# A change to a kernel

A Trainium2 kernel in raw Bass for eight cores. Each change is traced through the code before it is run; then its result is given, and at the end why.

## The inputs

The reference program's inputs, by name, type and shape, before any split over the cores:

~~~text
x: float32 [16, 1024, 256]
adj: float32 [16, 1024, 1024]
nodemask: int32 [16, 1024]
L0_gnn_W: float32 [256, 256]
L0_gnn_a1: float32 [256]
L0_gnn_a2: float32 [256]
L0_gnn_g1: float32 [1024]
L0_gnn_b1: float32 [1024]
L0_gnn_g2: float32 [1024]
L0_gnn_b2: float32 [1024]
L0_gnn_g3: float32 [256]
L0_gnn_b3: float32 [256]
L1_gnn_eps: float32 [1]
L1_gnn_W1: float32 [256, 512]
L1_gnn_b1: float32 [512]
L1_gnn_W2: float32 [512, 256]
L1_gnn_b2: float32 [256]
L2_gnn_W: float32 [256, 256]
L3_gnn_weight: float32 [256, 256]
L3_gnn_bias: float32 [256]
~~~

## The kernel

This version passes the check below. Parts that the changes do not touch are left out, as marked.

~~~python
import math
from contextlib import ExitStack
import concourse.bass as bass
from concourse import mybir
ACT = mybir.ActivationFunctionType
ALU = mybir.AluOpType
F32 = mybir.dt.float32
F16 = mybir.dt.float16
BF16 = mybir.dt.bfloat16
I32 = mybir.dt.int32
AX = mybir.AxisListType.X
P = 128
# ... lines 13 to 21 left out
        self.B, self.N, self.D = x.shape
        self.H = w1.shape[1]
        self.T = self.N // P
# ... lines 25 to 27 left out
def after(e, sem, value):
    if value > 0:
        e.wait_ge(sem, value)
# ... lines 31 to 34 left out
def row_stats_end(e, n, T, D, st, small, sums, ve, sems):
# ... lines 36 to 38 left out
    e.tensor_tensor(small[:, 0, :], st[:, :, 1], st[:, :, 4], ALU.subtract).then_inc(ln_small, 1)
# ... lines 40 to 46 left out
def split(e, hi, lo, src, copied, done):
    e.tensor_copy(hi, src).then_inc(copied[0], 1)
    e.wait_ge(copied[0], copied[1])
    e.tensor_tensor(lo, src, hi, ALU.subtract).then_inc(done, 1)
def split_view(wh, T):
    return wh[:].rearrange("p t d -> p (t d)").bitcast(F16).rearrange("p (t c d) -> p t c d", t=T, c=2)
def nodes_block(nc, S, x, wt, w, a12, keep, wh_dram, wh_stored):
    B, N, D, T, KD = S.B, S.N, S.D, S.T, S.KD
    XS, BANKS, G = 4, 3, S.T // 2
# ... lines 56 to 58 left out
    with ExitStack() as ctx:
        sb = lambda name, shape, dt: ctx.enter_context(nc.sbuf_tensor(name, shape, dt))
        ps = lambda name, shape, dt: ctx.enter_context(nc.psum_tensor(name, shape, dt))
        sem = lambda name: ctx.enter_context(nc.semaphore(name))
        xin = [sb(f"a_xin{k}", [P, T, D], F32) for k in range(XS)]
        wt32, w32, a32 = sb("a_wt32", [P, KD, D], F32), sb("a_w32", [P, KD, D], F32), sb("a_a32", [P, KD, 2], F32)
        wt_hi, wt_lo = sb("a_wt_hi", [P, KD, D], F16), sb("a_wt_lo", [P, KD, D], F16)
        u32, u_parts = sb("a_u32", [P, KD, 2], F32), sb("a_u_parts", [P, KD, 4], F16)
# ... lines 67 to 71 left out
        hth = [sb(f"a_hth{q}", [P, KD, N], F16) for q in range(2)]
        htl = [sb(f"a_htl{q}", [P, KD, N], F16) for q in range(2)]
# ... lines 74 to 96 left out
        ident, ident16 = keep["ident"], keep["ident16"]
# ... lines 98 to 122 left out
        def _(e):
            e.memset(ident[:], 0.0).then_inc(consts, 1)
            e.wait_ge(consts, 1)
            e.affine_select(out=ident[:], in_=ident[:], compare_op=ALU.not_equal, fill=1.0,
# ... lines 127 to 130 left out
            e.tensor_copy(ident16[:], ident[:]).then_inc(consts, 1)
            e.wait_ge(consts, 5)
            for b in range(B):
                e.wait_ge(ln_var, b + 1)
                after(e, h_ready, (b - 1) * T)
                e.tensor_tensor(rstd[:, b % 2, :], ve[:], keep["minus_half"][:, 0:T], ALU.pow).then_inc(ln_rstd, 1)
        @block.vector
        def _(e):
            def shifts(b):
                e.wait_ge(ln_rstd, b + 1)
                after(e, h_ready, (b - 1) * T)
                e.scalar_tensor_tensor(shift[:, b % 2, :], sums[:], -0.5, rstd[:, b % 2, :],
                                       ALU.mult, ALU.mult).then_inc(ln_shift, 1)
            def turned_low(b, k):
                e.wait_ge(hth_ready, b * 2 + k + 1)
                e.tensor_tensor(htl[b % 2][:, :, nodes(k)], turned[k][:], hth[b % 2][:, :, nodes(k)],
                                ALU.subtract).then_inc(htl_ready, 1)
# ... lines 148 to 150 left out
            def wh_low(b, g):
                e.wait_ge(high_done, b * len(LOW) + LOW.index(g) + 1)
                if b == 0:
                    e.sem_inc(low_done, 1)
                    return
                parts, whole = tiles_of(whs, b, g, True)
                e.tensor_tensor(parts[:, :, 1, :], whole, parts[:, :, 0, :], ALU.subtract).then_inc(low_done, 1)
# ... lines 158 to 181 left out
        def _(e):
            def h_values(b, tiles):
                if tiles[0] == 0:
                    e.wait_ge(ln_shift, b + 1)
                    after(e, h_turned, b * 2)
# ... lines 187 to 189 left out
            def turned_high(b, k):
                e.wait_ge(h_turned, b * 2 + k + 1)
                if b >= 2 and k == 0:
                    e.wait_ge(wh_done, (b - 1) * G)
                    after(e, ef_graphs, b - 1)
                e.activation(hth[b % 2][:, :, nodes(k)], turned[k][:], ACT.Copy).then_inc(hth_ready, 1)
            def take(b, g):
# ... lines 197 to 199 left out
                if g in PLAIN:
                    plain, whole = tiles_of(wh, b, g, False)
                    e.activation(plain, whole, ACT.Copy).then_inc(plain_done, 1)
                if g in LOW:
                    parts, whole = tiles_of(whs if b else wh, b, g, True)
                    e.activation(parts[:, :, 0, :] if b else parts, whole, ACT.Copy).then_inc(high_done, 1)
# ... lines 206 to 216 left out
        def _(e):
# ... lines 218 to 224 left out
            def turn(b, k):
                e.wait_ge(h_ready, (b + 1) * T)
                after(e, htl_ready, (b - 1) * 2 + k + 1)
                for t in range(T // 2):
                    for d in range(KD):
                        mm = e.transpose(turned[k][:, d, t * P:(t + 1) * P], h[:, k * T // 2 + t, d * P:(d + 1) * P], ident[:])
                mm.then_inc(h_turned, 1)
            def products(dst, parts):
                for n, (ht, part) in enumerate(parts):
                    mm = e.matmul(dst[:, 0:part.shape[-1]], ht, part, start=(n == 0), stop=(n == len(parts) - 1), skip_group_check=True)
# ... lines 235 to 241 left out
            def wh_pairs(b, gs):
                for g in gs:
                    if b * G + g >= BANKS:
                        after_pair(e, *divmod(b * G + g - BANKS, G))
                    for t in (g, g + G):
                        hi, lo = (part[b % 2][:, :, t * P:(t + 1) * P] for part in (hth, htl))
                        mm = products(bank_of(b, g)[:, t // G, :], [part for k in range(KD) for part in (
                            (hi[:, k, :], wt_hi[:, k, :]), (hi[:, k, :], wt_lo[:, k, :]), (lo[:, k, :], wt_hi[:, k, :]))])
                    mm.then_inc(wh_done, 1)
            for k in range(2):
                turn(0, k)
            e.wait_ge(w_lo_done, 2)
            for b in range(B):
# ... lines 255 to 258 left out
                if b + 1 < B:
                    for k in range(2):
                        turn(b + 1, k)
# ... lines 262 to 267 left out
def tables_block(nc, S, vecs, keep, ahead, first_logits, wh_stored, wh_dram, e_dram, tau_dram, adj_t):
    B, N, T = S.B, S.N, S.T
    TAUS, RING, MOM = 3, 3, 8
    SIGNED = range(1, T, 3)
    COMPARED = tuple(t for t in range(T) if t not in SIGNED)
    with ExitStack() as ctx:
        sb = lambda name, shape, dt: ctx.enter_context(nc.sbuf_tensor(name, shape, dt))
        ps = lambda name, shape, dt: ctx.enter_context(nc.psum_tensor(name, shape, dt))
        sem = lambda name: ctx.enter_context(nc.semaphore(name))
# ... lines 277 to 285 left out
        var1, ve1, r1, A, absA, sgA, nsgA, neg, cut, base, Er, Vr, t1, t2, t3, t4, ve2, r2, A2, C2, mean2, k8, a0 = (
# ... lines 287 to 296 left out
        above = sb("b_above", [P, RING, N], BF16)
        signs = sb("b_signs", [P, RING, N], BF16)
# ... lines 299 to 329 left out
        ecol, fcol, ident, ones = keep["ecol"], keep["fcol"], keep["ident"], keep["ones"]
# ... lines 331 to 366 left out
        def _(e):
# ... lines 368 to 372 left out
            e.transpose(pt[:, 0:P], e_by_graph[:].rearrange("p b t -> p (b t)"), ident[:]).then_inc(e_turned, 1)
            e.wait_ge(tau_ready, 1)
            e.transpose(ptau[:, 0:P], tau_by_graph[:].rearrange("p b t -> p (b t)"), ident[:]).then_inc(tau_turned, 1)
            e.wait_ge(ends_ready, 1)
            e.transpose(pends[0:2, 0:P], ends[:], ident[:]).then_inc(ends_turned, 1)
# ... lines 378 to 380 left out
            for b in range(B):
                for t in range(T):
# ... lines 383 to 390 left out
                    for j in range(T):
                        mm = e.matmul(pms[:, b, j, 0:7], chosen[:, n % RING, j * P:(j + 1) * P], mom[:, t, b, 0:7],
# ... lines 393 to 398 left out
            e.transpose(pends[0:2 * B, P:2 * P], tops[:].rearrange("p c b -> p (c b)"), ident[:]).then_inc(tops_turned, 1)
# ... lines 400 to 402 left out
        def _(e):
            for b in range(B):
                e.wait_ge(tau_loaded[b % TAUS], (b // TAUS + 1) * 16)
                for k, t in enumerate(SIGNED):
                    n = b * len(SIGNED) + k
                    after(e, signs_used, n - RING + 1)
                    e.activation(signs[:, n % RING, :], tb[b % TAUS][:], ACT.Sign, bias=ecol[:, t, b:b + 1],
                                 scale=-1.0).then_inc(signs_done, 1)
            e.wait_ge(ahead["e_loaded"][0], 16)
            e.activation(p_e[:], ahead["eb"][0][:], ACT.Copy).then_inc(e_placed, 1)
# ... lines 413 to 416 left out
        def _(e):
# ... lines 418 to 429 left out
            need(put(e.tensor_tensor(fd[:], fcol[:], wide(fbar[:]), ALU.subtract)))
# ... lines 431 to 472 left out
            for (k, c, src), part in zip(srcs, parts):
                need(part)
                lefts.append(put(e.tensor_tensor(left[:, c], src, cell(k), ALU.subtract)))
# ... lines 476 to 495 left out
            for (k, c, src), part in zip(srcs, parts):
                need(part)
                lefts.append(put(e.tensor_tensor(left[:, 2 + c], left[:, c], cell(k + 1), ALU.subtract)))
# ... lines 499 to 511 left out
            e.tensor_scalar(end_diag[:], ident[0:2, 0:2], end[:], None, ALU.mult).then_inc(end_diag_ready, 1)
            need(put(e.tensor_scalar(cut, b1, 0.0, None, ALU.max)))
            need(shifted)
            put(e.tensor_tensor(D[:], C[:], wide(cut), ALU.subtract))
            below = put(e.tensor_tensor(t1, b1, cut, ALU.subtract))
# ... lines 517 to 531 left out
            need(put(e.tensor_tensor(span[:], ends[:, 0:1], ends[:, 1:2], ALU.subtract)))
# ... lines 533 to 540 left out
            for b in range(B):
                e.wait_ge(tau_loaded[b % TAUS], (b // TAUS + 1) * 16)
                for k, t in enumerate(COMPARED):
                    m = b * len(COMPARED) + k
                    after(e, above_used, m - RING + 1)
                    e.tensor_scalar(above[:, m % RING, :], tb[b % TAUS][:], ecol[:, t, b:b + 1], None,
# ... lines 547 to 575 left out
            need(put(e.tensor_tensor(t1, t1, cut, ALU.mult)))
            first = put(e.tensor_tensor(t2, above_all[:, 1, :], t1, ALU.subtract))
            second = put(e.tensor_tensor(t3, t1, cut, ALU.mult))
# ... lines 579 to 583 left out
            mean_relu = put(e.tensor_tensor(Er, t2, cut, ALU.add))
            squares = put(e.tensor_tensor(t1, t2, t2, ALU.mult))
            need(mean_relu)
            spread = put(e.tensor_tensor(t4, Er, b1, ALU.subtract))
            need(squares)
            relu_variance = put(e.scalar_tensor_tensor(Vr, t3, 1.0 / BN, t1, ALU.mult, ALU.subtract))
# ... lines 590 to 603 left out
            need(put(e.tensor_tensor(C2, b2, C2, ALU.subtract)))
# ... lines 605 to 619 left out
            e.tensor_scalar(top_diag[:], ident[0:2 * B, 0:2 * B], top[:], None, ALU.mult).then_inc(top_diag_ready, 1)
            e.wait_ge(tops_done, 1)
            need(put(e.tensor_copy(tops[:].rearrange("p c b -> p (c b)"), pm[:, 3 * B:5 * B])))
            need(put(e.tensor_tensor(slope[:], tops[:, 0, :], tops[:, 1, :], ALU.subtract)))
# ... lines 624 to 627 left out
            need(put(e.tensor_tensor(level[:], tops[:, 0, :], level[:], ALU.subtract)))
            levels = put(e.tensor_scalar(level[:], level[:], -LIFT, None, ALU.add))
            need(turns)
            e.tensor_tensor(al[:], wide(t1), u, ALU.subtract).then_inc(rises_ready, 1)
            need(levels)
            put(e.tensor_tensor(shift[:], w, per_graph(level[:]), ALU.subtract))
# ... lines 634 to 640 left out
def attend_loads(e, S, ahead, wh_dram, e_dram, adj_t):
    eb, wh, adjr = ahead["eb"], ahead["wh"], ahead["adjr"]
# ... lines 643 to 646 left out
    def load_adj(g):
        b, t = g // S.T, g % S.T
        e.dma_start(adjr[:, g % ADJ, :], adj_t[b, t * P:(t + 1) * P, :]).then_inc(ahead["adj_loaded"][g % ADJ], 16)
    return load_e, load_wh, load_adj
def attend_block(nc, S, keep, ahead, first_logits, wh_dram, e_dram, z_dram, g3b3, early, x, adj_t, weights):
    B, N, D, T, KD, OWN = S.B, S.N, S.D, S.T, S.KD, S.OWN
# ... lines 653 to 657 left out
    with ExitStack() as ctx:
        sb = lambda name, shape, dt: ctx.enter_context(nc.sbuf_tensor(name, shape, dt))
        ps = lambda name, shape, dt: ctx.enter_context(nc.psum_tensor(name, shape, dt))
        sem = lambda name: ctx.enter_context(nc.semaphore(name))
        ident, ones = keep["ident"], keep["ones"]
        rA, rC, sg, al, shift = (keep[k] for k in ("rA", "rC", "sg", "al", "shift"))
        eb, wh, adjr = ahead["eb"], ahead["wh"], ahead["adjr"]
# ... lines 665 to 669 left out
        pth = sb("c_pth", [P, 2, N], F16)
        ptl = sb("c_ptl", [P, 2, N], F16)
# ... lines 672 to 708 left out
        def _(e):
            load_e, load_wh, load_adj = attend_loads(e, S, ahead, wh_dram, e_dram, adj_t)
            e.dma_start(g3b3_sb[:], g3b3.rearrange("p (c k) -> p c k", c=2)).then_inc(const_loaded, 16)
            def spread_inverse(b):
# ... lines 713 to 715 left out
                after(e, norm_done, KD * b)
# ... lines 717 to 740 left out
        def add_prob(e, b, t):
            g = b * T + t
            e.wait_ge(exp_done, g + 1)
            after(e, acc_done, summed(g) - 1)
            if t == 1:
                after(e, sum_done, b - 1)
# ... lines 747 to 765 left out
        def _(e):
            def products(b, t):
# ... lines 768 to 776 left out
                for o in range(KD):
                    if t == 0:
                        after(e, u_taken, (b - 1) * KD + o + 1)
                    own = slice(o * P, (o + 1) * P)
                    if is_split(g):
                        s = splits(g) % 2
                        terms = [(whs[b % 2][:, t, w, own], p[:, s, half(h)], h)
                                 for w, ps_ in ((0, (pth, ptl)), (1, (pth,))) for p in ps_ for h in range(2)]
# ... lines 785 to 793 left out
            def sums(b):
# ... lines 795 to 797 left out
                after(e, rinv_done, b)
# ... lines 799 to 801 left out
            def turn_inverse(b):
# ... lines 803 to 805 left out
                if b == B - 1:
                    e.wait_ge(y_done, TILES)
                    for k in range(T):
                        mm = e.matmul(p_e[:, k * P:(k + 1) * P], rinv[:, k:k + 1].to_broadcast([P, P]), ident[:], start=True, stop=True)
                    mm.then_inc(last_spread, 1)
                    return
                after(e, rows_ready, b)
                e.transpose(p_zt[0:T, 0:P], rinv[:], ident[:]).then_inc(rinv_turned, 1)
# ... lines 814 to 844 left out
        def _(e):
            def relu(b, t):
# ... lines 847 to 851 left out
                after(e, exp_done, g - YR + 1)
                e.activation(y[:, g % YR, :], eb[b % 2][:], ACT.Relu, bias=rC[:, t, b:b + 1],
                             scale=rA[:, t:t + 1]).then_inc(relu_done, 1)
            def place_e(b):
# ... lines 856 to 858 left out
                after(e, y_done, b * T)
                e.activation(p_e[:], eb[b % 2][:], ACT.Copy).then_inc(e_placed, 1)
# ... lines 861 to 870 left out
            def high(b, t):
                if not 1 <= b < B:
                    return
                g = b * T + t
                s = splits(g)
                e.wait_ge(mask_done, g + 1)
                if s >= 2:
                    e.wait_ge(pv_done, split_tile(s - 2) + 1)
                e.activation(pth[:, s % 2, :], masked[:, g % MR, :], ACT.Copy).then_inc(pth_done, 1)
            def squares(b, o):
# ... lines 881 to 886 left out
                after(e, square_done, n - 1)
                e.activation(unread[:, n % 2, :], u_of(b)[:, o, :], ACT.Square, bias=minus_centre[:, o:o + 1],
                             accum_out=square3[:, o, b - 1:b]).then_inc(square_done, 1)
            def take(b, o):
                if b == B - 1 and o == 0:
                    e.wait_ge(last_spread, 1)
                    e.wait_ge(norm_done, KD * b)
                    e.activation(rinv_all[:], p_e[:], ACT.Copy).then_inc(last_taken, 1)
                if not 0 <= b < B - 1:
                    return
                if o == 0:
                    e.wait_ge(u_first, b + 1)
                    if b >= 2:
                        after(e, square_done, (b - 2) * KD)
                else:
                    e.wait_ge(pv_done, (b + 1) * T)
                e.activation(u_of(b)[:, o, :], p_u[:, o, :], ACT.Copy).then_inc(u_taken, 1)
# ... lines 904 to 926 left out
            high(1, 1)
# ... lines 928 to 946 left out
            for i in range(4, B + LAG):
                exp(i - 2, 3)
                take(i - 3, 0)
                high(i - 2, 1)
# ... lines 951 to 970 left out
        def _(e):
# ... lines 972 to 979 left out
            def mask(b, t):
# ... lines 981 to 989 left out
                e.tensor_tensor(masked[:, g % MR, :], prob[:, g % PR, :], adjr[:, g % ADJ, :], ALU.mult).then_inc(mask_done, 1)
# ... lines 991 to 993 left out
            def low(b, t):
                if not 1 <= b < B:
                    return
                g = b * T + t
                s = splits(g)
                e.wait_ge(pth_done, s + 1)
                if s >= 2:
                    e.wait_ge(pv_done, split_tile(s - 2) + 1)
                e.tensor_tensor(ptl[:, s % 2, :], masked[:, g % MR, :], pth[:, s % 2, :], ALU.subtract).then_inc(ptl_done, 1)
            def invert(b):
# ... lines 1004 to 1006 left out
                after(e, rinv_turned, b)
                e.reciprocal(rinv[:], p_z[:, 0:T]).then_inc(rinv_done, 1)
            def inverse_rows(b):
# ... lines 1010 to 1012 left out
                after(e, rows_stored, 16 * b)
# ... lines 1014 to 1068 left out
            low(1, 1)
# ... lines 1070 to 1094 left out
            low(2, 1)
            mask(2, 3)
            for i in range(3, B + LAG):
# ... lines 1098 to 1120 left out
                low(i, 1)
# ... lines 1122 to 1135 left out
            link(e.scalar_tensor_tensor(ve3, variance, 1.0 / B, ve3, ALU.mult, ALU.subtract))
# ... lines 1137 to 1148 left out
            e.tensor_tensor(shift3, g3b3_sb[:, 1, :], moved, ALU.subtract)
            e.tensor_tensor(shift3_up, shift3_up, moved, ALU.subtract)
FIN_VAR = 10
def layers_block(nc, S, x, adj, adj_t, mask, b1c, b2r, b3r, eps, keep, ahead, early, out):
    B, N, D, T, KD, H, KH = S.OWN, S.N, S.D, S.T, S.KD, S.H, S.KH
    assert B == 2
    BANKS = 4
    RING = 3
    ups = lambda q: [("up", q, g) for g in range(2)]
    order = ups(0) + ups(1)
    COVER, COVER_AT = (("mlp", 1, 1), ("pv", 0, T - 1)), 3
    turned_in = lambda layer, q: [("hi%d" % layer, q, 0), ("lo%d" % layer, q, 0)]
# ... lines 1161 to 1166 left out
    for q in range(2):
        order += [("int", q, d) for d in range(KD)]
        for s in range(T + 3):
            order += [("sim", q, s)] if s < T else []
            order += [COVER[q]] if s == COVER_AT else []
            order += [("turn", q, s - 2)] if 2 <= s <= T + 1 else []
            order += turned_in(*((2, 1), (3, 0))[q]) if s == T + 1 else []
            order += [("pv", q, s - 3)] if s >= 3 and ("pv", q, s - 3) not in COVER else []
# ... lines 1175 to 1179 left out
    with ExitStack() as ctx:
        sb = lambda name, shape, dt: ctx.enter_context(nc.sbuf_tensor(name, shape, dt))
        ps = lambda name, shape, dt: ctx.enter_context(nc.psum_tensor(name, shape, dt))
        sem = lambda name: ctx.enter_context(nc.semaphore(name))
        ident, ident16, norm3 = keep["ident"], keep["ident16"], keep["norm3"]
# ... lines 1185 to 1187 left out
        hh, hl = two("hh", [P, T, D], F16), two("hl", [P, T, D], F16)
        hth = [ahead["wh"][1][:].rearrange("p t d -> p (t d)").bitcast(F16).rearrange("p (q k n) -> p q k n", q=2, k=KD)[:, q] for q in range(2)]
        htl = [ahead["eb"][q][:].bitcast(F16).rearrange("p (k n) -> p k n", k=KD) for q in range(2)]
        zx = early["zx"]
        zparts = [zx[q][:].rearrange("p t d -> p (t d)").bitcast(F16).rearrange("p (c k n) -> p c k n", c=2, k=KD) for q in range(2)]
        zh, zl = [v[:, 0] for v in zparts], [v[:, 1] for v in zparts]
        hidh, hidl = two("hidh", [P, KH, N], F16), two("hidl", [P, KH, N], F16)
        in_f32 = lambda buf: buf[:].rearrange("p f n -> p (f n)").bitcast(F32).rearrange("p (k n) -> p k n", k=KD)
        elu, up = [in_f32(hidh[q]) for q in range(2)], [in_f32(hidl[q]) for q in range(2)]
        suph = [hidh[q][:].rearrange("p f n -> p (f n)")[:, 0:T * D].rearrange("p (t d) -> p t d", t=T) for q in range(2)]
        supl = [hidl[q][:].rearrange("p f n -> p (f n)")[:, 0:T * D].rearrange("p (t d) -> p t d", t=T) for q in range(2)]
        kept, neg = two("kept", [P, N], BF16), two("neg", [P, N], BF16)
        maski = sb("d_maski", [P, N], I32)
        z, tmp = (own[q][:].rearrange("p k n -> p (k n)").rearrange("p (t d) -> p t d", t=T) for q in range(2))
        hid32 = tmp.rearrange("p t d -> p (t d)").rearrange("p (a n) -> p a n", a=2)
        adjr = ahead["adjr"]
# ... lines 1204 to 1209 stand in the diff
        w3h, w3l = sb("d_w3h", [P, KD, D], F16), sb("d_w3l", [P, KD, D], F16)
        b1 = sb("d_b1", [P, KH], F32)
        bias = sb("d_bias", [P, 2, D], F32)
        wide_bias = lambda n: bias[:, n, :].unsqueeze(1).to_broadcast([P, T, D])
        eps1 = sb("d_eps1", [P, 1], F32)
        diah, dial = sb("d_diah", [P, P], F16), sb("d_dial", [P, P], F16)
        st, small, sums = sb("d_st", [P, T, 6], F32), sb("d_small", [P, 4, T], F32), sb("d_sums", [P, T], F32)
        ve, rstd, shift = (sb(f"d_{n}", [P, T], F32) for n in ("ve", "rstd", "shift"))
        rowmax, negmax = sb("d_rowmax", [P, 2], F32), sb("d_negmax", [P, 2], F32)
        rowsum, rinv = sb("d_rowsum", [P, 4], F32), sb("d_rinv", [P, 4], F32)
        bank = [ps(f"d_bank{k}", [P, N], F32) for k in range(BANKS)]
        dia32 = keep["C"][:].rearrange("p t b -> p (t b)")
        w_hi, w_lo, setup = sem("d_w_hi"), sem("d_w_lo"), sem("d_setup")
        consts_loaded, bias_added = sem("d_consts_loaded"), sem("d_bias_added")
        norm_exp, norm_up, elu_up = sem("d_norm_exp"), sem("d_norm_up"), sem("d_elu_up")
        x_moved = sem("d_x_moved")
        adjt_loaded = [[sem(f"d_adjt_loaded{q}{h}") for h in range(2)] for q in range(2)]
        row_loaded = [sem(f"d_row_loaded{k}") for k in range(RING)]
        row_kept = sem("d_row_kept")
        mask_loaded, neg_ready, kept_ready = sem("d_mask_loaded"), sem("d_neg_ready"), sem("d_kept_ready")
        ln_stats, ln_small, ln_var = sem("d_ln_stats"), sem("d_ln_small"), sem("d_ln_var")
        ln_rstd, ln_shift = sem("d_ln_rstd"), sem("d_ln_shift")
        h_ready, hh_ready, hl_ready = sem("d_h_ready"), sem("d_hh_ready"), sem("d_hl_ready")
        bank_full, bank_free = sem("d_bank_full"), sem("d_bank_free")
        hi_done = sem("d_hi_done")
        first_ends, first_var, first_rstd, first_shift, first_hh = (
# ... lines 1236 to 1241 stand in the diff
        highs = [key for key in order if key[0] in ("agg", "hi2", "int", "turn", "hi3", "sup")]
        full = lambda key: place[key] + 1
        free = lambda key: place[key] + 1 + BANKS
        hi = lambda key: highs.index(key) + 1
        tile = lambda key: bank[place[key] % BANKS]
        ln = lambda layer, q: 2 * (layer - 1) + q
        sims = lambda q, s: q * T + s
        @block.sync
        def _(e):
            for dst, src in ((b1[:], b1c), (eps1[:], eps.partition_broadcast(P)), (bias[:, 0, :], b2r[0].partition_broadcast(P)),
                             (bias[:, 1, :], b3r[0].partition_broadcast(P))):
                e.dma_start(dst, src).then_inc(consts_loaded, 16)
            def load_row(g):
                q, s = g // T, g % T
                e.dma_start(adjr[:, g % RING, :], adj[q, s * P:(s + 1) * P, :]).then_inc(row_loaded[g % RING], 16)
            for g in range(RING):
                load_row(g)
# ... lines 1259 to 1268 stand in the diff
                    e.wait_ge(bank_free, free(("out", q, g)))
                    e.dma_start(result[:, part, :], xs[q][:, part, :]).then_inc(stored, 16)
            e.wait_ge(stored, 16 * 4)
        @block.gpsimd
        def _(e):
            def load_adjt(q, h, tiles):
                part = slice(h * (N // 2), (h + 1) * (N // 2))
                rows = adj_t[q].rearrange("(t p) n -> p t n", p=P)
                e.dma_start(adjt[q][:, tiles, part], rows[:, tiles, part]).then_inc(adjt_loaded[q][h], 16)
            def rstds(n):
                e.wait_ge(ln_var, n + 1)
                after(e, h_ready, n * T)
                e.tensor_tensor(rstd[:], ve[:], keep["minus_half"][:, 0:T], ALU.pow).then_inc(ln_rstd, 1)
            def add_bias3(q):
                e.wait_ge(h_ready, (ln(3, q) + 1) * T)
                e.tensor_tensor(xs[q][:], xs[q][:], wide_bias(1), ALU.add).then_inc(bias_added, 1)
            def mask_rows(q, first, past):
                e.wait_ge(kept_ready, q + 1)
                for s in range(first, past):
                    g = q * T + s
                    e.wait_ge(row_loaded[g % RING], 16 * (g // RING + 1))
                    row = adjr[:, g % RING, :]
# ... lines 1291 to 1310 left out
        def _(e):
            def into(key):
                e.wait_ge(bank_free, place[key] + 1)
                return tile(key)
            def products(dst, parts, last):
                for n, (a, m) in enumerate(parts):
                    mm = e.matmul(dst, a, m, start=(n == 0), stop=(n == len(parts) - 1))
                if last:
                    mm.then_inc(bank_full, 1)
            def add_products(dst, parts, first=False, last=False):
                for n, (a, m) in enumerate(parts):
                    mm = e.matmul(dst, a, m, start=(first and n == 0), stop=(last and n == len(parts) - 1), skip_group_check=True)
                return mm
            halves = [slice(h * 512, (h + 1) * 512) for h in range(N // 512)]
            cut = lambda n: slice(n * P, (n + 1) * P)
            def by_columns(keys, parts, ready):
                for step in range(2):
                    e.wait_ge(*ready[step])
                    for key in keys:
                        dst = tile(key) if step else into(key)
                        for half in halves:
                            mm = add_products(dst[:, half], parts(key, step, half), first=(step == 0), last=(step == 1))
                        if step == 1:
                            mm.then_inc(bank_full, 1)
            def by_rows(keys, parts, ready):
                per_bank = 512 // D
                for step in range(2):
                    e.wait_ge(*ready[step]) if ready[step] else None
                    for key in keys:
                        dst = tile(key) if step else into(key)
                        for t in range(T // 2):
                            mm = add_products(dst[:, t * D:(t + 1) * D], parts(key, step, key[2] * T // 2 + t),
                                              first=(step == 0 and t % per_bank == 0), last=(step == 1))
                        if step == 1:
                            mm.then_inc(bank_full, 1)
            def first_ups():
                for g in range(2):
                    dst = into(("up", 0, g))
                    for k in range(KD):
                        e.wait_ge(elu_up, KD * g + k + 1)
                        for t in range(T // 2):
                            mm = e.transpose(dst[:, t * D + k * P:t * D + (k + 1) * P], elu[0][:, k, cut(g * T // 2 + t)], ident[:])
                    mm.then_inc(bank_full, 1)
            def ups(q):
                for k in range(KD):
                    e.wait_ge(elu_up, 2 * KD + k + 1)
                    for g in range(2):
                        dst = tile(("up", q, g)) if k else into(("up", q, g))
                        for t in range(T // 2):
                            mm = e.transpose(dst[:, t * D + k * P:t * D + (k + 1) * P], elu[q][:, k, cut(g * T // 2 + t)], ident[:])
                        if k == KD - 1:
                            mm.then_inc(bank_full, 1)
            def turns(q, layer):
                for name, src, ready in (("hi", hh[q], hh_ready), ("lo", hl[q], hl_ready)):
                    dst = into((f"{name}{layer}", q, 0))
                    dst = dst[:].bitcast(F16).rearrange("p (k n) -> p k n", k=KD)
                    e.wait_ge(ready, ln(layer, q) + 1)
                    for k in range(KD):
                        for t in range(T):
                            mm = e.transpose(dst[:, k, cut(t)], src[:, t, cut(k)], ident16[:])
                    mm.then_inc(bank_full, 1)
            def mlp(key, step, t):
                fs = (KH - 1,) if step else range(KH - 1)
# ... lines 1374 to 1379 stand in the diff
            def aggregate_first():
                rows = [into(("agg", 0, d)) for d in range(KD)]
                for g in range(2):
                    e.wait_ge(first_hh, g + 1)
                    for d in range(KD):
                        for h, half in enumerate(halves):
                            if g == 0 and d == 0:
                                e.wait_ge(adjt_loaded[0][h], 16)
                            for t in range(g * T // 2, (g + 1) * T // 2):
                                e.matmul(rows[d][:, half], hh[0][:, t, cut(d)], adjt[0][:, t, half], skip_group_check=True,
                                         start=(t == 0), stop=False)
                ups(1)
                e.wait_ge(setup, 4)
                for d in range(KD):
                    for t in range(T):
                        for dia in (diah, dial):
                            e.matmul(rows[d][:, cut(t)], hh[0][:, t, cut(d)], dia[:], start=False, stop=False, skip_group_check=True)
                e.wait_ge(hl_ready, ln(1, 0) + 1)
                for d in range(KD):
                    for h, half in enumerate(halves):
                        for t in range(T):
                            e.matmul(rows[d][:, half], hl[0][:, t, cut(d)], adjt[0][:, t, half], skip_group_check=True,
                                     start=False, stop=False)
                    for t in range(T):
                        mm = e.matmul(rows[d][:, cut(t)], hl[0][:, t, cut(d)], diah[:], start=False, stop=(t % (T // 2) == T // 2 - 1),
                                      skip_group_check=True)
                    mm.then_inc(bank_full, 1)
            def layer1(q):
                if q == 0:
                    aggregate_first()
                for d in range(KD if q else 0):
                    key = ("agg", q, d)
                    dst = into(key)
                    for a, ready, dias in ((hh[q], hh_ready, (diah, dial)), (hl[q], hl_ready, (diah,))):
                        if d == 0:
                            e.wait_ge(ready, ln(1, q) + 1)
                        for h, half in enumerate(halves):
                            if d == 0 and a is hh[q]:
                                e.wait_ge(adjt_loaded[q][h], 16)
                            for t in range(T):
                                mm = e.matmul(dst[:, half], a[:, t, cut(d)], adjt[q][:, t, half], skip_group_check=True,
                                              start=(t == 0 and a is hh[q]), stop=False)
                            for t in range(h * T // 2, (h + 1) * T // 2):
                                for dia in dias:
                                    mm = e.matmul(dst[:, cut(t)], a[:, t, cut(d)], dia[:], start=False,
                                                  stop=(a is hl[q] and t == (h + 1) * T // 2 - 1), skip_group_check=True)
                    mm.then_inc(bank_full, 1)
                e.wait_ge(w_lo, 1)
                def hid(key, step, half):
                    return [(w[:, step, cut(key[2])], m[q][:, step, half]) for w, m in ((w1h, zh), (w1l, zh), (w1h, zl))]
                by_columns([("hid", q, f) for f in range(2)], hid,
                           [(bank_free, free(("agg", q, 0))), (bank_free, free(("agg", q, 1)))])
                for f in range(2, KH):
                    key = ("hid", q, f)
                    dst = into(key)
                    for h, half in enumerate(halves):
                        products(dst[:, half], hid(key, 0, half) + hid(key, 1, half), h == len(halves) - 1)
# ... lines 1437 to 1439 left out
                by_rows([("mlp", q, 0)], mlp, [(bank_free, free(("hid", q, KH - 2))), (bank_free, free(("hid", q, KH - 1)))])
                if q == 0:
                    by_rows([("mlp", 0, 1)], mlp, [None, None])
            def layer2(q):
                e.wait_ge(bank_free, free(("lo2", q, 0)))
                e.wait_ge(w_lo, 3)
                for d in range(KD):
                    dst = into(("int", q, d))
                    for h, half in enumerate(halves):
                        products(dst[:, half], [(w[:, k, cut(d)], m[q][:, k, half]) for k in range(KD)
                                                for w, m in ((wlh, hth), (wlh, htl), (wll, hth))], h == len(halves) - 1)
                def sim(key, step, half):
                    return [(a[q][:, step, cut(key[2])], m[q][:, step, half])
                            for a, m in ((zh, hth), (zh, htl), (zl, hth))]
                by_columns([("sim", q, s) for s in range(2)], sim,
                           [(bank_free, free(("int", q, 0))), (bank_free, free(("int", q, 1)))])
                for s in range(2, T + 3):
                    if s < T:
                        key = ("sim", q, s)
                        dst = into(key)
                        for h, half in enumerate(halves):
                            products(dst[:, half], sim(key, 0, half) + sim(key, 1, half), h == len(halves) - 1)
                    if s == COVER_AT and q == 0:
                        by_rows([COVER[0]], mlp, [None, None])
                    elif s == COVER_AT:
# ... lines 1465 to 1474 stand in the diff
                    if s >= 3 and ("pv", q, s - 3) not in COVER:
                        values(q, s - 3)
            def layer3(q):
                e.wait_ge(bank_free, free(("lo3", q, 0)))
                e.wait_ge(w_lo, 4)
                for g in range(2):
                    dst = into(("sup", q, g))
                    for t in range(T // 2):
                        products(dst[:, t * D:(t + 1) * D],
                                 [(a[q][:, k, cut(g * T // 2 + t)], w[:, k, :]) for k in range(KD)
                                  for a, w in ((hth, w3h), (hth, w3l), (htl, w3h))], t == T // 2 - 1)
                def outs(key, step, t):
                    return [(adjt[q][:, m, cut(t)], sp[:, m, :]) for m in range(step * T // 2, (step + 1) * T // 2)
                            for sp in (suph[q], supl[q])]
                by_rows([("out", q, 0)], outs, [(bank_free, free(("sup", q, 0))), (bank_free, free(("sup", q, 1)))])
# ... lines 1490 to 1497 left out
        def _(e):
# ... lines 1499 to 1523 left out
            def h_high(layer, q):
                n = ln(layer, q)
                e.wait_ge(h_ready, n * T + T)
                e.activation(hh[q][:], h32[layer, q], ACT.Copy).then_inc(hh_ready, 1)
            def high(key, dst, src):
                e.wait_ge(bank_full, full(key))
                e.activation(dst, src, ACT.Copy).then_inc(hi_done, 1)
            def turned(q, layer):
                key = (f"hi{layer}", q, 0)
                high(key, hth[q], tile(key)[:].bitcast(F16).rearrange("p (k n) -> p k n", k=KD))
            def layer1(q):
                n, m = ((1, 1), (2, 0))[q]
                e.wait_ge(x_moved, q + 1)
                high(("agg", q, 0), zh[q][:, 0, :], tile(("agg", q, 0))[:])
                if q == 1:
                    h_values(n, m)
                high(("agg", q, 1), zh[q][:, 1, :], tile(("agg", q, 1))[:])
# ... lines 1541 to 1544 left out
                for f in range(KH):
                    key = ("hid", q, f)
                    e.wait_ge(bank_full, full(key))
                    if f >= 2 or q == 1:
                        e.wait_ge(bank_free, free(("hid", q, f - 2) if f >= 2 else ("hid", 0, f + 2)))
                    else:
                        e.wait_ge(hl_ready, ln(1, 0) + 1)
                    e.activation(hid32[:, f % 2, :], tile(key)[:], ACT.Relu, bias=b1[:, f:f + 1]).then_inc(hid32_done, 1)
                    if (q, f) == (0, 1):
                        h_high(n, m)
                if q == 1:
                    turned(0, 2)
            def layer2(q):
                n, m = ((2, 1), (3, 0))[q]
                for d in range(KD):
                    high(("int", q, d), zh[q][:, d, :], tile(("int", q, d))[:])
                for s in range(T + 2):
                    if s >= 2:
                        r = s - 2
# ... lines 1564 to 1574 stand in the diff
                        h_high(n, m)
                turned(*((1, 2), (0, 3))[q])
            def layer3(q):
                for g in range(2):
                    key = ("sup", q, g)
                    high(key, suph[q][:, g * T // 2:(g + 1) * T // 2, :], tile(key)[:].rearrange("p (t d) -> p t d", d=D))
                if q == 0:
                    h_values(3, 1)
                    h_high(3, 1)
                    turned(1, 3)
            first_exps()
            exps(1)
            first_h()
            for layer in (layer1, layer2, layer3):
                for q in range(2):
                    layer(q)
        @block.vector
        def _(e):
            e.sem_inc(bank_free, BANKS)
            def identity_parts():
# ... lines 1595 to 1597 left out
                e.tensor_scalar(dia32[:], ident[:], eps1[:], None, ALU.mult).then_inc(setup, 1)
# ... lines 1599 to 1601 left out
                e.tensor_tensor(dial[:], dia32[:], diah[:], ALU.subtract).then_inc(setup, 1)
# ... lines 1603 to 1609 left out
            def first_half_stats(g):
                mine = slice(g * T // 2, (g + 1) * T // 2)
                e.wait_ge(bank_free, free(("up", 0, g)))
# ... lines 1613 to 1616 left out
                e.tensor_tensor(small[:, 0, mine], st[:, mine, 1], st[:, mine, 4], ALU.subtract).then_inc(first_ends, 1)
# ... lines 1618 to 1628 left out
            def first_x(q, g):
                rows = zx[q][:, g * T // 2:(g + 1) * T // 2, :]
                e.wait_ge(bank_full, full(("up", q, g)))
                e.scalar_tensor_tensor(rows, tile(("up", q, g))[:].rearrange("p (t d) -> p t d", d=D), -1.0, rows,
                                       ALU.add, ALU.add).then_inc(bank_free, 1)
            def first_stats(q):
                for g in range(2):
                    first_x(q, g)
                for g in range(2):
                    e.wait_ge(bank_free, free(("up", q, g)))
# ... lines 1639 to 1651 left out
            def h_low(layer, q):
                e.wait_ge(hh_ready, ln(layer, q) + 1)
                e.tensor_tensor(hl[q][:], h32[layer, q], hh[q][:], ALU.subtract).then_inc(hl_ready, 1)
            def low(key, dst, src, high):
                e.wait_ge(hi_done, hi(key))
                e.tensor_tensor(dst, src, high, ALU.subtract).then_inc(bank_free, 1)
            def z_low(key):
                name, q, d = key
                low(key, zl[q][:, d, :], tile(key)[:], zh[q][:, d, :])
            def hidden_low(q, f):
                n = q * KH + f
                e.wait_ge(hid32_done, n + 1)
                e.tensor_copy(hidh[q][:, f, :], hid32[:, f % 2, :]).then_inc(hidh_done, 1)
                e.wait_ge(hidh_done, n + 1)
                e.tensor_tensor(hidl[q][:, f, :], hid32[:, f % 2, :], hidh[q][:, f, :], ALU.subtract).then_inc(bank_free, 1)
            def sup_low(q, g):
                key = ("sup", q, g)
                part = slice(g * T // 2, (g + 1) * T // 2)
                low(key, supl[q][:, part, :], tile(key)[:].rearrange("p (t d) -> p t d", d=D), suph[q][:, part, :])
# ... lines 1671 to 1676 stand in the diff
                e.wait_ge(bank_full, full(key))
                e.tensor_copy(htl[q], tile(key)[:].bitcast(F16).rearrange("p (k n) -> p k n", k=KD)).then_inc(bank_free, 2)
            def add(key, q, g):
                e.wait_ge(bank_full, full(key))
                if key[0] == "out":
                    e.wait_ge(bias_added, q + 1)
                rows = xs[q][:, g * T // 2:(g + 1) * T // 2, :]
                e.tensor_tensor(rows, tile(key)[:].rearrange("p (t d) -> p t d", d=D), rows, ALU.add).then_inc(bank_free, 1)
            def masks(q):
                e.wait_ge(mask_loaded, q * 16 + 16)
                e.tensor_scalar(neg[q][:], maski[:], 0, NEG, ALU.is_equal, ALU.mult).then_inc(neg_ready, 1)
                e.wait_ge(neg_ready, q + 1)
                e.tensor_scalar(kept[q][:], neg[q][:], 0.0, None, ALU.is_equal).then_inc(kept_ready, 1)
            def move_x(q):
                e.wait_ge(bank_free, free(("up", q, 1)))
                e.tensor_tensor(xs[q][:], zx[q][:], wide_bias(0), ALU.add).then_inc(x_moved, 1)
            def layer1(q):
# ... lines 1694 to 1713 left out
                if q == 0:
                    e.wait_ge(bank_free, free(("mlp", 0, 1)))
            def values(q, r):
                e.wait_ge(rinv_done, sims(q, r) + 1)
                e.wait_ge(bank_full, full(("pv", q, r)))
                e.scalar_tensor_tensor(xs[q][:, r, :], tile(("pv", q, r))[:, 0:D], rinv[:, r % 4:r % 4 + 1],
                                       xs[q][:, r, :], ALU.mult, ALU.add).then_inc(bank_free, 1)
            def layer2(q):
                norm = ((2, 1), (3, 0))[q]
                for d in range(KD):
                    z_low(("int", q, d))
                for s in range(T + 3):
                    if s < T:
                        key = ("sim", q, s)
# ... lines 1728 to 1735 stand in the diff
                            inverse(q, s - 2)
                        e.tensor_tensor_reduce(y[:, s % 2, :], y[:, s % 2, :], neg[q][:], 1.0, -BIG,
                                               ALU.add, ALU.max, rowmax[:, s % 2:s % 2 + 1]).then_inc(max_found, 1)
# ... lines 1739 to 1744 stand in the diff
                        else:
                            values(0, T - 1)
                        e.wait_ge(bank_free, free(COVER[q]))
                    if 2 <= s <= T + 1:
# ... lines 1749 to 1756 stand in the diff
                        values(q, s - 3)
                    if 3 <= s < 5:
                        stats_part(*norm, range((s - 3) * 4, (s - 2) * 4))
                    if s == 5:
                        shifts(*norm)
                    if s == 7:
                        h_low(*norm)
                if q == 1:
                    e.wait_ge(bank_free, free(("pv", 1, T - 1)))
            def layer3(q):
                if q == 0:
                    stats(3, 1)
                    sup_low(q, 0)
                    shifts(3, 1)
# ... lines 1771 to 1784 left out
            def first_low():
                e.wait_ge(first_hh, 2)
                e.wait_ge(h_ready, T)
                e.tensor_tensor(hl[0][:], z, hh[0][:], ALU.subtract).then_inc(hl_ready, 1)
                e.sem_inc(hh_ready, 1)
# ... lines 1790 to 1799 left out
            e.sem_inc(ln_small, 5)
            e.sem_inc(ln_var, 1)
            e.sem_inc(ln_rstd, 1)
            e.sem_inc(ln_shift, 1)
# ... lines 1804 to 1812 left out
def graph_layers(nc, x, adj, adj_t, mask, wt, w, a12, vecs, g3b3, w1, w2, wl2, w3, b1c, b2r, b3r, eps, out):
    S = Shapes(x, w1)
    B, N, D, T, KD = S.B, S.N, S.D, S.T, S.KD
# ... lines 1816 to 1820 left out
    with ExitStack() as ctx:
        sb = lambda name, shape, dt: ctx.enter_context(nc.sbuf_tensor(name, shape, dt))
        wh_stored = [ctx.enter_context(nc.semaphore(f"wh_stored{q}")) for q in range(2)]
        keep = {
            "ident": sb("ident", [P, P], F32),
            "ident16": sb("ident16", [P, P], F16),
# ... lines 1827 to 1835 left out
        ahead = {
            "eb": [sb(f"eb{q}", [P, N], F32) for q in range(2)],
            "wh": [sb(f"wh{q}", [P, T, D], F32) for q in range(2)],
            "adjr": sb("adjr", [P, ADJ, N], F32),
# ... lines 1840 to 1847 left out
        early = {
            "own": [sb(f"own_u{q}", [P, KD, N], F32) for q in range(S.OWN)],
            "zx": [sb(f"d_zx{q}", [P, T, D], F32) for q in range(2)],
            "adjt": [sb(f"d_adjt{q}", [P, T, N], F16) for q in range(2)],
# ... lines 1852 to 1906 left out
~~~

## The check

Each version is built for the chip and then run in the instruction-level simulator with its race detector on. The run must end, and the outputs must be finite and agree with the reference within bounds. A version can fail by a data race, a semaphore race, a deadlock, NaN or inf, wrong values, a read of memory that it has not written, or a refusal by the build. The simulator fills memory that was never written with NaN and refuses most reads of bytes that still belong to an earlier tile.

## Change 1, to the kernel above

~~~diff
--- before.py
+++ after.py
@@ -1204,6 +1204,8 @@
         h32 = {(1, 0): z, (1, 1): z, (2, 0): z, (2, 1): tmp, (3, 0): tmp, (3, 1): tmp}
         normed = lambda layer, q: (zx if layer == 1 else xs)[q]
         pth, ptl = sb("d_pth", [P, 2, T, P], F16), sb("d_ptl", [P, 2, T, P], F16)
+        yh = maski[:].bitcast(F16).rearrange("p (c n) -> p c n", c=2)
+        yl = adjr[:, RING, :].bitcast(F16).rearrange("p (c n) -> p c n", c=2)
         w1h, w1l = sb("d_w1h", [P, KD, H], F16), sb("d_w1l", [P, KD, H], F16)
         w2h, w2l = sb("d_w2h", [P, KH, D], F16), sb("d_w2l", [P, KH, D], F16)
         wlh, wll = sb("d_wlh", [P, KD, D], F16), sb("d_wll", [P, KD, D], F16)
@@ -1236,6 +1238,8 @@
             sem(f"d_first_{n}") for n in ("ends", "var", "rstd", "shift", "hh"))
         hid32_done, hidh_done = sem("d_hid32_done"), sem("d_hidh_done")
         max_found = sem("d_max_found")
+        yh_done, yl_done = sem("d_yh_done"), sem("d_yl_done")
+        hi_turned = [sem(f"d_hi_turned{k}") for k in range(2)]
         max_done, prob_done, rinv_done = sem("d_max_done"), sem("d_prob_done"), sem("d_rinv_done")
         stored = sem("d_stored")
         block = ctx.enter_context(nc.Block())
@@ -1259,10 +1263,15 @@
             for q in range(2):
                 after(e, neg_ready, q)
                 e.dma_start(maski[:], mask[q].partition_broadcast(P)).then_inc(mask_loaded, 16)
-            for g in range(RING, 2 * T):
-                p = g - RING
-                e.wait_ge(bank_free, free(("sim", p // T, p % T)))
-                load_row(g)
+            for n in range(2 * T):
+                q, s = n // T, n % T
+                if n + RING < 2 * T:
+                    e.wait_ge(bank_free, free(("sim", q, s)))
+                    load_row(n + RING)
+                if n >= 2:
+                    e.wait_ge(bank_full, full(("pv", (n - 2) // T, (n - 2) % T)))
+                e.wait_ge(yh_done, n + 1)
+                e.dma_start_transpose(pth[:, s % 2], yh[:, s % 2, :]).then_inc(hi_turned[s % 2], 16)
             for q in range(2):
                 result = out[q].rearrange("(t p) d -> p t d", p=P)
                 for g, part in enumerate((slice(0, T // 2), slice(T // 2, T))):
@@ -1374,6 +1383,7 @@
                 return [(a[key[1]][:, f, cut(t)], w[:, f, :]) for f in fs for a, w in ((hidh, w2h), (hidh, w2l), (hidl, w2h))]
             def values(q, r):
                 dst = into(("pv", q, r))
+                e.wait_ge(hi_turned[r % 2], 16 * (sims(q, r) // 2 + 1))
                 e.wait_ge(bank_free, free(("turn", q, r)))
                 products(dst[:, 0:D], [(a[:, r % 2, t, :], m[q][:, t, :]) for t in range(T)
                                        for a, m in ((pth, hh), (pth, hl), (ptl, hh))], True)
@@ -1465,10 +1475,10 @@
                         values(0, T - 1)
                     if s <= T + 1:
                         r = s - 2
-                        dst = into(("turn", q, r))
-                        e.wait_ge(prob_done, sims(q, r) + 1)
+                        dst = into(("turn", q, r))[:].bitcast(F16)
+                        e.wait_ge(yl_done, sims(q, r) + 1)
                         for t in range(T):
-                            mm = e.transpose(dst[:, cut(t)], y[:, r % 2, cut(t)], ident[:])
+                            mm = e.transpose(dst[:, cut(t)], yl[:, r % 2, cut(t)], ident16[:])
                         mm.then_inc(bank_full, 1)
                     if s == T + 1:
                         turns(*((1, 2), (0, 3))[q])
@@ -1564,11 +1574,15 @@
                         if r >= 2:
                             e.wait_ge(bank_full, full(("pv", q, r - 2)))
                         key = ("turn", q, r)
-                        high(key, pth[:, r % 2], tile(key)[:].rearrange("p (t n) -> p t n", t=T))
+                        high(key, ptl[:, r % 2], tile(key)[:].bitcast(F16)[:, 0:N].rearrange("p (t n) -> p t n", t=T))
                     if s < T:
-                        e.wait_ge(max_done, sims(q, s) + 1)
+                        k = sims(q, s)
+                        e.wait_ge(max_done, k + 1)
                         e.activation(y[:, s % 2, :], y[:, s % 2, :], ACT.Exp, bias=negmax[:, s % 2:s % 2 + 1],
                                      accum_out=rowsum[:, s % 4:s % 4 + 1]).then_inc(prob_done, 1)
+                        e.wait_ge(prob_done, k + 1)
+                        after(e, hi_turned[s % 2], 16 * (k // 2))
+                        e.activation(yh[:, s % 2, :], y[:, s % 2, :], ACT.Copy).then_inc(yh_done, 1)
                     if s == 5:
                         h_values(n, m)
                     if s == 6:
@@ -1671,6 +1685,12 @@
             def inverse(q, r):
                 e.wait_ge(prob_done, sims(q, r) + 1)
                 e.reciprocal(rinv[:, r % 4:r % 4 + 1], rowsum[:, r % 4:r % 4 + 1]).then_inc(rinv_done, 1)
+            def probs_low(q, r):
+                k = sims(q, r)
+                e.wait_ge(yh_done, k + 1)
+                if k >= 2:
+                    e.wait_ge(bank_full, full(("turn", (k - 2) // T, (k - 2) % T)))
+                e.tensor_tensor(yl[:, r % 2, :], y[:, r % 2, :], yh[:, r % 2, :], ALU.subtract).then_inc(yl_done, 1)
             def turned(q, layer):
                 key = (f"lo{layer}", q, 0)
                 e.wait_ge(hi_done, hi((f"hi{layer}", q, 0)))
@@ -1728,8 +1748,7 @@
                         n = sims(q, s)
                         e.wait_ge(bank_full, full(key))
                         e.wait_ge(row_kept, n + 1)
-                        if s >= 2:
-                            e.wait_ge(bank_full, full(("turn", q, s - 2)))
+                        after(e, yl_done, n - 1)
                         e.tensor_tensor(y[:, s % 2, :], tile(key)[:], adjr[:, (q * T + s) % RING, :], ALU.mult).then_inc(bank_free, 1)
                         e.wait_ge(bank_free, free(key))
                         if s >= 2:
@@ -1739,6 +1758,8 @@
                         e.wait_ge(max_found, n + 1)
                         e.tensor_scalar(negmax[:, s % 2:s % 2 + 1], rowmax[:, s % 2:s % 2 + 1], -1.0, None,
                                         ALU.mult).then_inc(max_done, 1)
+                    if 1 <= s <= T:
+                        probs_low(q, s - 1)
                     if s == COVER_AT:
                         if q == 0:
                             add(COVER[0], 1, 1)
@@ -1749,8 +1770,8 @@
                         r = s - 2
                         if s >= T:
                             inverse(q, r)
-                        key = ("turn", q, r)
-                        low(key, ptl[:, r % 2], tile(key)[:].rearrange("p (t n) -> p t n", t=T), pth[:, r % 2])
+                        e.wait_ge(hi_done, hi(("turn", q, r)))
+                        e.sem_inc(bank_free, 1)
                     if s == T + 1:
                         turned(*((1, 2), (0, 3))[q])
                     if s >= 3 and ("pv", q, s - 3) not in COVER:
~~~

### Trace

1. The diff, hunk by hunk.
- Views: `yh` is `maski` as F16 [P,2,N]; `yl` is `adjr[:, RING, :]` as F16 [P,2,N].
- New semaphores: `yh_done`, `yl_done`, `hi_turned[2]`.
- Sync: one loop over 2T tiles loads row n+RING, then transposes `yh` into `pth` by DMA.
- TensorE `values`: one extra wait, on `hi_turned`.
- TensorE turn: F16 transposes of `yl`, after `yl_done`.
- ScalarE: `high` of a turn now fills `ptl`; after each exp it writes `yh`.
- VectorE: new `probs_low` writes `yl`; the guard on y becomes `yl_done`; the turn's `low` becomes `wait_ge(hi_done)` plus `sem_inc(bank_free, 1)`.

2. Shapes. The factors 4 + 4 in `stats_part` and the 512-wide halves fit T=8, N=1024, D=256. `maski` is 4096 bytes per partition, which is 2048 F16, so [2,1024] fits. `adjr` rows are also 4096 bytes. `adjr` has ADJ slots, and ADJ's value stands in a left-out line; slot 3 exists only if ADJ is at least 4. Nothing more can be said of that.

3. Is `maski` still being read when `yh` is first written? `masks(1)` reads it on VectorE. The printed `layer2` holds no call of `masks`, so its call site is left out. If it precedes layer2(0), `e.wait_ge(neg_ready, q + 1)` finishes the read before any `max_done` of layer2, and ScalarE's exp waits for `max_done`. That closes it under that placement.

4. Operand legality. The DMA transpose is issued from sync on 2-byte data, 128 partitions, into SBUF. The Trainium skill allows the plain DMA transpose on SP or ACT, for 2-byte types with an SBUF destination. All new transposes share one queue, so they do not form two streams among themselves. The PE transpose uses F16 input, `ident16` and an F16 view, as `turns` does. Eight blocks of 128 F16 fill 2048 bytes, one bank.

5. Slots of `pth`. Tile n is read by pv n, and DMA n waits `full(("pv", n-2))` before writing that slot. `hi_turned[n%2]` reaches 16*(n//2+1) after tile n: n=0 gives 16, n=7 gives 64, n=8 gives 80. `values` waits for exactly that count. `yh` for k waits 16*(k//2), which is every earlier transpose of its slot, so a slot never has two DMAs on its semaphore.

6. Slots of `y`, `yl`, `ptl`. The y product for n waits `yl_done` n-1, so `yl` of n-2 has finished; that in turn waited for `yh_done`. `yl` for k waits for turn k-2 in `bank_full`. `ptl` for r>=2 waits for pv r-2. For (1,1) the guard is `full(turn(1,1))`, and pv(0,7) precedes that turn on TensorE, whose matmuls complete in order. These close.

7. Deadlock at the seam? DMA n=9 waits for pv(0,7), which TensorE issues in q=1 at s=3. Before it stand sim(1,3) and turn(1,0), and the latter needs `yl_done` 9. `yl` 8 needs `yh_done` 9, which needs `hi_turned[0]` 64, that is n=6, which is past. Row 11 is loaded at n=8 and row 12 at n=9 before the wait. pv(0,7) itself needs n=7 and the bank of sim(1,1), both reachable. `yh` 11 needs DMA 9, hence pv(0,7), which does not need `yh` 11. No cycle.

8. First trips. Sync n=0 waits for sim 0 free, loads row 3, waits `yh_done` 1. VectorE makes `yl` 0 at s=1. TensorE turns it at s=2; ScalarE copies it at s=2; VectorE frees the bank at s=2. pv 0 follows at s=3. All advance.

9. The replaced free. Previously the turn's bank was freed by a VectorE instruction, on completion: `e.tensor_tensor(...).then_inc(bank_free, 1)`. Now it is `e.wait_ge(hi_done, ...)`, then `e.sem_inc(bank_free, 1)`, with no datapath instruction attached. The Trainium skill's PSUM page states that an increment on a sequencer instruction waits only for earlier instructions to be dispatched, not completed. Can it overtake an earlier VectorE increment of `bank_free`?

10. Middle steps, s=2 to 7. The y product increments `bank_free` and is followed by `e.wait_ge(bank_free, free(key))`, so earlier increments have arrived before the `sem_inc`. At s=3 the cover is waited for as well. Closed there.

11. Steps s=8 and s=9 have no sim and so no such wait. Let turn 6 have place p. The order is pv4 at p-1, turn6 p, pv5 p+1, turn7 p+2, hi p+3, lo p+4, pv6 p+5. At s=8 VectorE ends with `values(q, 5)`, which reads pv5's bank and increments `bank_free` on completion. At s=9 it runs `inverse`, waits `hi_done` for turn7, and issues the `sem_inc`.

12. Does `hi_done` of turn7 imply that values(5) finished? ScalarE waits for turn7 and for pv5 in `bank_full`. TensorE's turn7 waits for `yl_done` 8, from `probs_low(7)`, which comes before values(5) at s=8. Its bank wait reaches only place p-2. Neither leads back to values(5). The two increments are therefore unordered.

13. Who waits on them? pv6 enters by `into`, `wait_ge(bank_free, p+6)`, meaning places through p+1 freed, and p+5 is the same bank as p+1 modulo 4. The count can be met with turn7's `sem_inc` standing in for values(5). TensorE's other waits before it, `hh_ready` and `hl_ready`, are served by `h_low` at s=7, earlier than values(5). The following wait for turn 6's free and `hi_turned` add nothing. Nothing printed closes this.

14. Does s=8 fail too? values(4) against turn6's `sem_inc`: the first waiter is `into(hi)` at p+3, and TensorE has by then passed `yl_done` 8, issued behind values(4) on the strict FIFO. That one is covered; s=9 is not.

15. Values. `yh` plus `yl` is the same F16 split as before, made before the transpose rather than after, so precision is unchanged.

16. Weighing. Deadlock, slots and numbers hold. What remains is `sem_inc(bank_free, 1)` at s=9, unordered with values(5)'s increment while pv6's wait may count either. In wall time values(5) probably ends first, so the failure depends on the detector ordering by semaphores. Whether it grants order to a `sem_inc` behind an in-flight VectorE instruction is uncertain. The forecast is a report of a semaphore race on `bank_free`, with a pass the close alternative.

Verdict before the run: it fails with a semaphore race (chance of passing: 44 in 100).

### Result

The version failed with a semaphore race.

~~~text
SemaphoreRace: DVE (I-11379) increments semaphore 225:d_bank_free from 49 to 50 and is not ordered after PE (I-9827)'s wait for it >= 49, which can be met by DVE (I-11375) (incremented it to 49) and also by this update: on hardware the wait may pass after either.
~~~

## Trying a fix

Step 13 found it. PE's wait for 49 on `d_bank_free` is pv6's `into`; DVE I-11375 is `values(q, 5)` and I-11379 the turn7 `sem_inc`. The repair must order every turn's `sem_inc` behind all earlier frees, so VectorE waits for `free(key) - 1` first.

~~~diff
--- before.py
+++ after.py
@@ -1771,5 +1771,7 @@
                         if s >= T:
                             inverse(q, r)
-                        e.wait_ge(hi_done, hi(("turn", q, r)))
+                        key = ("turn", q, r)
+                        e.wait_ge(hi_done, hi(key))
+                        e.wait_ge(bank_free, free(key) - 1)
                         e.sem_inc(bank_free, 1)
                     if s == T + 1:
~~~

Every lower place has then been freed before a turn's `sem_inc`, so an increment to 50 comes after the one to 49, and neither can stand in for the other. The awaited count consists of VectorE's own earlier increments, in place order, so no cycle arises if `free(key) - 1` counts them exactly, the cover included. A fault hidden in the second q, where the covers and DMA transposes overlap the seam, is the remaining risk. A pass is likely. Chance of passing: 87 in 100.

The patched version passed the check.

The pass confirms that ordering each turn's `sem_inc` behind the earlier frees removes the race; it does not test the match of 49 and 50 to pv6, `values(q, 5)` and turn7. That match, stated flatly, took the left-out lines 1161 to 1166 for granted. The patch cures the fault; no chip ran it. VectorE's sequencer now holds there until `values` lands. By the same reasoning a wait for its free after `values(q, s - 3)` would also serve (not run). That the repair must order every turn's `sem_inc` was too strict: by steps 10 and 14 only the one at s=9 lacked an order that a wait needed.

## Why change 1 failed

The deciding rule is from the Trainium skill's PSUM page: a sequencer instruction waits only for earlier instructions to be dispatched. Before the change, `low(key, ptl[:, r % 2], ...)` incremented on completion of in-order VectorE work. On a chip harm is possible (not run): if the places are as taken, pv6 and pv5 share bank 0 (48 % 4 = 44 % 4 = 0), and pv6 could write it while VectorE still reads.

The trace in hindsight. The forecast before the first run was right. Steps 11 to 13 decided it.

Step 13 is false in one clause: `hh_ready` and `hl_ready` "are served by `h_low` at s=7". Only `hl_ready` is; `hh_ready` comes from ScalarE's `h_high`, at s=6. The conclusion stands, as both precede `values(5)`.

Step 16's doubt whether the detector grants order to a `sem_inc` behind in-flight work is settled: it does not. Steps 2 (ADJ) and 3 (the call of `masks`) rested on left-out lines; the pass of the patched version settles both for the simulator.

To carry over. When a counted increment moves from an engine instruction to a bare `sem_inc`, check at each trip, the last ones included, whether earlier increments of that semaphore from the same engine have landed before it, and which wait could count either. The bare increment is safe where it comes after the increments that the wait counts, and also where it comes after the wait itself.
